# A change to a kernel

A Trainium2 kernel in raw Bass. Each change is traced through the code before it is run; then its result is given, and at the end why.

## The inputs

From the reference program:

~~~python
kernel_name = 'mk_gnn_ffn_d1_gnn_r32_6d5f16'
~~~

The reference program's inputs, by name, type and shape:

~~~text
x: float32 [3125, 256]
src: int32 [53125]
dst: int32 [53125]
L0_gnn_W1: float32 [256, 256]
L0_gnn_a1_src: float32 [4, 64]
L0_gnn_a1_dst: float32 [4, 64]
L0_gnn_b1: float32 [256]
L0_gnn_ln_g: float32 [256]
L0_gnn_ln_b: float32 [256]
L0_gnn_W2: float32 [256, 256]
L0_gnn_a2_src: float32 [1, 256]
L0_gnn_a2_dst: float32 [1, 256]
L0_gnn_b2: float32 [256]
L0_ffn_Wr: float32 [256, 8]
L0_ffn_br: float32 [8]
L0_ffn_ln_g: float32 [8, 256]
L0_ffn_ln_b: float32 [8, 256]
L0_ffn_W1: float32 [8, 256, 1024]
L0_ffn_b1: float32 [8, 1024]
L0_ffn_W2: float32 [8, 1024, 256]
L0_ffn_b2: float32 [8, 256]
~~~

## The kernel

This version passes the check below. Parts that the changes do not touch are left out, as marked.

~~~python
import numpy as np
import concourse.bass as bass
from concourse import mybir
from contextlib import ExitStack
P = 128
N, D = 3125, 256
HEADS, CH = 4, 64
E_IN = 53125
LOOPS = 625
EXPERTS, HID = 8, 1024
SLOPE, EPS = 0.2, 1e-5
NT = (N + P - 1) // P
LAST = N - (NT - 1) * P
NPAD = NT * P
ROWS = (E_IN + P - 1) // P
LOOP_ROWS = (LOOPS + P - 1) // P
VIS_G = ROWS + NT - 1
VIS = 448
VC, VP = 4, VIS // 4
PAD_ROWS = ROWS + LOOP_ROWS + (VIS - VIS_G - LOOP_ROWS)
EMPTY_ROW = ROWS + LOOP_ROWS
PAD_DST = 9999
BV = 4
NB = VIS // BV
QB = 4
IT = NB // QB
AHEAD = 2
VTAB = VIS + AHEAD * BV
H1, W1T, TAB1 = HEADS, HEADS * (CH + 1), HEADS * (CH + 1) + 2 * HEADS
H2, W2T, TAB2 = 1, D + 1, D + 3
SPREAD = 60.0
MAX_TILES = (2 * N + EXPERTS * (P - 1)) // P + EXPERTS - 1
SLOT_TILES = 96
CHOICE_ROWS = 2 * NPAD
FC = HID // P
XCH = 6
BIG = 3.0e38
assert (VIS_G + LOOP_ROWS) <= VIS and VIS % (BV * QB) == 0
assert MAX_TILES + NT + 1 <= SLOT_TILES
FORCE_SORT = False
FORCE_MAX = False
def build(nc, x, src, dst, g_w1, g_a1s, g_a1d, g_b1, g_lng, g_lnb, g_w2, g_a2s, g_a2d, g_b2,
          f_wr, f_br, f_lng, f_lnb, f_w1, f_b1, f_w2, f_b2, out):
    f32, i32 = mybir.dt.float32, mybir.dt.int32
    ALU, ACT, AX = mybir.AluOpType, mybir.ActivationFunctionType, mybir.AxisListType
    RED = bass.bass_isa.ReduceOp
    ds = bass.ds
    def dram(name, shape, dt=f32):
        return nc.dram_tensor(name, shape, dt, kind="Internal").ap()
    edge_src = dram("edge_src", (PAD_ROWS * P, 1), i32)
    edge_dst = dram("edge_dst", (PAD_ROWS * P, 1), i32)
    tab1 = dram("tab1", (NPAD, TAB1))
    tab2 = dram("tab2", (NPAD, TAB2))
    xtab = dram("xtab", (NPAD, D))
    ytab = dram("ytab", (CHOICE_ROWS + P, D))
    with ExitStack() as ctx:
        def sb(name, shape, dt=f32):
            return ctx.enter_context(nc.sbuf_tensor(name, shape, dt))
        def sem(name):
            return ctx.enter_context(nc.semaphore(name))
        def sems(name, n):
            return [sem(f"{name}{k}") for k in range(n)]
        xs = sb("xs", [P, NT, D])
        tabs = sb("tabs", [P, NT, TAB1])
        acc = sb("acc", [P, NT + 1, W1T])
        G = sb("G", [P, QB * BV, TAB1])
        OH = sb("OH", [P, QB, BV, P])
        OHT = sb("OHT", [P, 2, BV * P])
        MSG = sb("MSG", [P, 2, BV, W1T])
        src_v = sb("src_v", [P, VTAB], i32)
        dst_v = sb("dst_v", [P, VTAB])
        tile_v = sb("tile_v", [1, VTAB], i32)
        IDX = sb("IDX", [P, QB, BV], i32)
        ident = sb("ident", [P, P])
        ones = sb("ones", [P, P])
        upper = sb("upper", [P, P])
        iota_p = sb("iota_p", [P, P])
        iota_i = sb("iota_i", [P, P], i32)
        part_i = sb("part_i", [P, 1], i32)
        part_f = sb("part_f", [P, 1])
        ed = sb("ed", [P, NT, HEADS])
        shift = sb("shift", [P, NT, HEADS])
        edc = sb("edc", [P, NT + 1, 2 * HEADS])
        es_mm = sb("es_mm", [P, 2 * HEADS])
        es_all = sb("es_all", [P, 2 * HEADS])
        Z = sb("Z", [P, 2, BV, 2 * HEADS])
        U = sb("U", [P, 2, BV, HEADS])
        WT = sb("WT", [P, 2, BV, HEADS])
        xn = sb("xn", [P, 2, D])
        xnT = sb("xnT", [P, 2, 2, P])
        stats = sb("stats", [P, NT, 6])
        mean = sb("mean", [P, NT])
        rstd = sb("rstd", [P, NT])
        tmp_a = sb("tmp_a", [P, NT])
        tmp_b = sb("tmp_b", [P, NT])
        var = sb("var", [P, NT])
        root = sb("root", [P, NT])
        tmp_c = sb("tmp_c", [P, NT])
        rden = sb("rden", [P, NT, HEADS])
        w1a = sb("w1a", [P, 2, D + 2 * HEADS])
        w2a = sb("w2a", [P, 2, D + 2])
        wr = sb("wr", [P, 2, EXPERTS])
        a1 = sb("a1", [P, 2, D])
        a2 = sb("a2", [P, 2, D])
        b1r = sb("b1r", [P, D])
        b2r = sb("b2r", [P, D])
        brr = sb("brr", [P, EXPERTS])
        prod = sb("prod", [P, D])
        vecs = sb("vecs", [P, P])
        cols = sb("cols", [P, 100])
        d_i = sb("d_i", [P, ROWS], i32)
        d_f = sb("d_f", [P, ROWS])
        dn_i = sb("dn_i", [P, 2], i32)
        junk = sb("junk", [P, ROWS])
        cnt = sb("cnt", [P, NT + 3])
        st = sb("st", [P, NT + 3])
        st_i = sb("st_i", [P, 2, NT], i32)
        lo_hi = sb("lo_hi", [P, 2, NT])
        nvis = sb("nvis", [P, NT])
        cum = sb("cum", [P, NT])
        off = sb("off", [P, NT])
        vnum = sb("vnum", [P, VC])
        v_i = sb("v_i", [P, VC], i32)
        ge = sb("ge", [P, VC, NT])
        vt = sb("vt", [P, VC])
        vr = sb("vr", [P, VC])
        vx = sb("vx", [P, VC])
        vy = sb("vy", [P, VC])
        row_i = sb("row_i", [P, VC], i32)
        rows_i = sb("rows_i", [P, 2, VC, P], i32)
        rows_f = sb("rows_f", [P, 2, VC, P])
        flags = sb("flags", [P, 3], i32)
        fl_f = sb("fl_f", [P, HEADS])
        bound = sb("bound", [P, NT + 1, HEADS])
        max_e = sb("max_e", [P, HEADS])
        below = sb("below", [P, NT + 2])
        limit = sb("limit", [P, NT + 2])
        start = sb("start", [P, NT + 1])
        ends = sb("ends", [P, 2], i32)
        lg = sb("lg", [P, NT, EXPERTS])
        lg2 = sb("lg2", [P, NT, EXPERTS])
        oh = sb("oh", [P, 2, NT, EXPERTS])
        ohm = sb("ohm", [P, NT, EXPERTS])
        cand = sb("cand", [P, NT, EXPERTS])
        inc = sb("inc", [P, NT, EXPERTS])
        pos_e = sb("pos_e", [P, NT, EXPERTS])
        top = sb("top", [P, 2, NT])
        first = sb("first", [P, NT])
        gate = sb("gate", [P, 2, NT])
        valid = sb("valid", [P, NT])
        iota_m8 = sb("iota_m8", [P, EXPERTS])
        pos = sb("pos", [P, 2, NT])
        pos_i = sb("pos_i", [P, 2, NT], i32)
        pa = sb("pa", [P, 2, NT])
        pb = sb("pb", [P, 2, NT])
        pai = sb("pai", [P, 2, NT], i32)
        pbi = sb("pbi", [P, 2, NT], i32)
        cid = sb("cid", [P, 2, NT])
        cid_i = sb("cid_i", [P, 2, NT], i32)
        ohb = sb("ohb", [P, 2, P])
        oha = sb("oha", [P, 2, SLOT_TILES])
        nt_i = sb("nt_i", [P, EXPERTS], i32)
        ntf = sb("ntf", [P, EXPERTS])
        ecum = sb("ecum", [P, EXPERTS])
        ebase = sb("ebase", [P, EXPERTS])
        etab = sb("etab", [P, 2, EXPERTS], i32)
        slot_f = sb("slot_f", [P, SLOT_TILES])
        slot_e = sb("slot_e", [P, SLOT_TILES])
        slot_g = sb("slot_g", [P, SLOT_TILES], i32)
        slot_s = sb("slot_s", [P, SLOT_TILES], i32)
        gi = sb("gi", [P, 1], i32)
        si = sb("si", [P, 1], i32)
        fw1 = sb("fw1", [P, 2, 2, HID])
        fw2 = sb("fw2", [P, 2, FC, D])
        fb2 = sb("fb2", [P, 2, D])
        g_flat = G[:, :, :].rearrange("p s c -> p (s c)")
        m_flat = MSG[:, :, :, :].rearrange("p a k c -> p (a k c)")
        xg = m_flat[:, 0:D]
        xeT = m_flat[:, D:2 * D].rearrange("p (k n) -> p k n", k=2)
        ys = m_flat[:, 2 * D:3 * D]
        hid = OHT[:, :, :].rearrange("p a (f n) -> p (a f) n", n=P)
        YL = g_flat[:, 0:4 * D].rearrange("p (s c) -> p s c", s=2)
        yo = g_flat[:, 4 * D:6 * D].rearrange("p (s c) -> p s c", s=2)
        yo2 = g_flat[:, 6 * D:8 * D].rearrange("p (s c) -> p s c", s=2)
        bank = [ctx.enter_context(nc.psum_tensor(f"bank{k}", [P, 512], f32)) for k in range(8)]
        HB = (0, 1, 4, 5)
        s_x = sems("x_loaded", 5)
        s_dst = sem("dst_loaded")
        s_dn = sem("dst_next_loaded")
        s_copy = sem("edges_copied")
        s_w = sem("graph_weights_loaded")
        s_vec = sem("vectors_loaded")
        s_pool = sem("pool_constants")
        s_zero = sem("tail_zeroed")
        s_dve = sem("dve_chain")
        s_cnt = sem("counts_ready")
        s_starts = sem("starts_summed")
        s_rows = sem("visit_rows_ready")
        s_tilt = sem("visit_tiles_on_one_row")
        s_rg = sem("edge_rows_gathered")
        s_rf = sem("edge_rows_as_float")
        s_rT = sem("edge_rows_transposed")
        s_vtab = sem("visit_tables_ready")
        s_vecT = sem("vectors_transposed")
        s_xn = sem("xn_ready")
        s_T = sem("tile_transposed")
        s_TS = sem("transposed_tile_in_sbuf")
        s_H = sem("tile_projected")
        s_HS = sem("projection_in_sbuf")
        s_HE = sem("scores_in_sbuf")
        s_tabw = sem("table_written")
        s_mm = sem("local_extremes")
        s_ar = sem("global_extremes")
        s_shift = sem("shifts_ready")
        s_oh = sem("onehot_ready")
        s_ohT = sem("onehot_transposed")
        s_ohS = sem("onehot_T_in_sbuf")
        s_look = sem("destination_scores_looked_up")
        s_u = sem("exponents_ready")
        s_exp = sem("weights_ready")
        s_msg = sem("messages_ready")
        s_idx = sem("indices_ready")
        s_grant = sem("gather_granted")
        s_sum = sem("messages_summed")
        s_acc = sem("sums_accumulated")
        s_g = sems("row_gathered", QB * BV)
        s_lg = sem("logits_ready")
        s_gx = sem("gate_exponent_ready")
        s_ge = sem("gate_exp_done")
        s_ohm = sem("choices_ready")
        s_pre = sem("ranks_ready")
        s_ob = sem("slot_onehot_ready")
        s_om = sem("slot_onehot_used")
        s_slot = sem("slots_ready")
        s_xt = sems("tokens_written", 2)
        s_fw = sems("expert_weights_loaded", 2)
        s_fwu = sem("expert_weights_used")
        s_gi = sem("token_indices_ready")
        s_gig = sem("token_gather_granted")
        s_xg = sem("tokens_gathered")
        s_xT = sem("tokens_transposed")
        s_xe = sem("expert_input_ready")
        s_h = sem("hidden_ready")
        s_hg = sem("hidden_activated")
        s_y = sem("expert_output_ready")
        s_ys = sem("expert_output_in_sbuf")
        s_sc = sem("results_scattered")
        s_yl = sems("results_loaded", 2)
        s_o = sem("output_ready")
        s_st = sems("output_stored", 2)
        s_var = sem("variances_ready")
        s_root = sem("roots_ready")
        s_ph = sem("phase_over")
        s_flag = sem("flags_ready")
        s_below = sem("edges_before_summed")
        s_src = sem("sources_loaded")
        s_sort = sem("sort_chain")
        s_place = sem("edge_place_ready")
        s_moved = sem("edge_moved")
        s_mi = sems("max_source_ready", 2)
        s_mg = sems("max_row_gathered", 2)
        s_md = sems("max_operands_ready", 2)
        s_mt = sems("max_scores_spread", 2)
        s_mc = sems("max_chain", 2)
        class Chain:
            def __init__(self, eng, sem_):
                self.eng, self.sem, self.n, self.i = eng, sem_, 0, None
            def link(self, ins):
                self.n += 1
                ins.then_inc(self.sem, 1)
                at = self.n if self.i is None else self.i * self.per + (self.n - self.first * self.per)
                self.eng.wait_ge(self.sem, at)
            def enter(self, i, first, per):
                self.i, self.first, self.per, self.start = i, first, per, self.n
            def leave(self, passes):
                assert self.n - self.start == self.per, (self.n - self.start, self.per)
                self.n = self.start + self.per * passes
                self.i = None
        def for_tiles(eng, body, chain=None, per=0):
            body(0, 0)
            body(1, 1)
            with eng.Fori(1, NT // 2) as j:
                if chain:
                    chain.enter(j, 1, 2 * per)
                t = j * 2
                body(t, 0)
                body(t + 1, 1)
            if chain:
                chain.leave(NT // 2 - 1)
            body(NT - 1, 0)
        def after(eng, sem_, value):
            if not isinstance(value, int) or value > 0:
                eng.wait_ge(sem_, value)
        def ring(eng, sem_, base, t):
            if not isinstance(t, int) or t >= 2:
                eng.wait_ge(sem_, base + t - 1)
        def for_tiles_but_last(eng, body):
            body(0, 0)
            body(1, 1)
            with eng.Fori(1, NT // 2) as j:
                t = j * 2
                body(t, 0)
                body(t + 1, 1)
        def skewed(eng, lead, follow):
            lead(0, 0)
            lead(1, 1)
            follow(0, 0)
            lead(2, 0)
            follow(1, 1)
            with eng.Fori(1, NT // 2) as j:
                t = j * 2
                lead(t + 1, 1)
                follow(t, 0)
                lead(t + 2, 0)
                follow(t + 1, 1)
            follow(NT - 1, 0)
        block = ctx.enter_context(nc.Block())
        @block.sync
        def _(sp):
            sp.dma_start(d_i[:, :], dst[0:ROWS, :].rearrange("r c -> (r c)").rearrange("(p j) -> p j", p=P)).then_inc(s_dst, 16)
            for c in range(NT // XCH):
                sp.dma_start(xs[:, c * XCH:(c + 1) * XCH, :],
                             x[c * XCH * P:(c + 1) * XCH * P, :].rearrange("(t p) d -> p t d", p=P)).then_inc(s_x[c], 16)
            sp.wait_ge(s_zero, 2)
            sp.dma_start(xs[0:LAST, NT - 1, :], x[(NT - 1) * P:N, :]).then_inc(s_x[4], 16)
            for c in range(2):
                sp.dma_start(fw1[:, c, :, :], f_w1[c].rearrange("(k p) n -> p k n", p=P)).then_inc(s_fw[c], 16)
                sp.dma_start(fw2[:, c, :, :], f_w2[c].rearrange("(k p) n -> p k n", p=P)).then_inc(s_fw[c], 16)
                sp.dma_start(fb2[:, c, :], f_b2[c:c + 1, :].partition_broadcast(P)).then_inc(s_fw[c], 16)
            for layer, (tab, width) in enumerate(((tab1, TAB1), (tab2, TAB2))):
                def write_tab(t):
                    sp.wait_ge(s_HS, layer * NT + t + 1)
                    sp.wait_ge(s_HE, layer * NT + t + 1)
                    sp.dma_start(tab[ds(t * P, P), :], tabs[:, t, 0:width]).then_inc(s_tabw, 16)
                with sp.Fori(0, NT) as t:
                    write_tab(t)
            def write_tokens(t, s):
                sp.wait_ge(s_xn, 2 * NT + t + 1)
                sp.dma_start(xtab[ds(t * P, P), :], xn[:, s, :]).then_inc(s_xt[s], 16)
            for_tiles(sp, write_tokens)
            with sp.Fori(1, EXPERTS // 2) as j:
                for c in range(2):
                    e = j * 2 + c
                    sp.wait_ge(s_fwu, e - 1)
                    sp.dma_start(fw1[:, c, :, :], f_w1[ds(e, 1)].rearrange("o (k p) n -> p (o k) n", p=P)).then_inc(s_fw[c], 16)
                    sp.dma_start(fw2[:, c, :, :], f_w2[ds(e, 1)].rearrange("o (k p) n -> p (o k) n", p=P)).then_inc(s_fw[c], 16)
                    sp.dma_start(fb2[:, c, :], f_b2[ds(e, 1), :].partition_broadcast(P)).then_inc(s_fw[c], 16)
            sp.wait_ge(s_ph, 5)
            ypair = ytab[0:CHOICE_ROWS, :].rearrange("(n k) d -> n (k d)", k=2)
            def load(t, s):
                ring(sp, s_o, 0, t)
                sp.dma_start(YL[:, s, :], ypair[ds(t * P, P), :]).then_inc(s_yl[s], 16)
            for_tiles_but_last(sp, load)
            sp.wait_ge(s_o, NT - 2)
            sp.dma_start(YL[0:LAST, 0, :], ypair[(NT - 1) * P:N, :]).then_inc(s_yl[0], 16)
        @block.gpsimd
        def _(pool):
            pool.memset(ident[:, :], 0.0).then_inc(s_pool, 1)
            pool.memset(ones[:, :], 1.0).then_inc(s_pool, 1)
            pool.iota(iota_i[:, :], [[1, P]], base=0, channel_multiplier=0).then_inc(s_pool, 1)
            pool.iota(part_i[:, :], [[1, 1]], base=0, channel_multiplier=1).then_inc(s_pool, 1)
            pool.iota(v_i[:, :], [[VP, VC]], base=0, channel_multiplier=1).then_inc(s_pool, 1)
            pool.iota(cid_i[:, :, :], [[1, 2], [2 * P, NT]], base=1, channel_multiplier=2).then_inc(s_pool, 1)
            pool.wait_ge(s_pool, 6)
            pool.affine_select(out=ident[:, :], in_=ident[:, :], compare_op=ALU.not_equal, fill=1.0,
                               base=0, pattern=[[-1, P]], channel_multiplier=1).then_inc(s_pool, 1)
            pool.affine_select(out=upper[:, :], in_=ones[:, :], compare_op=ALU.is_gt, fill=0.0,
                               base=0, pattern=[[1, P]], channel_multiplier=-1).then_inc(s_pool, 1)
            pool.wait_ge(s_copy, 32)
            pool.wait_ge(s_flag, 1)
            unsorted = pool.value_load(flags[0:1, 0:1], min_val=0, max_val=1)
            with pool.If(unsorted > 0):
                pool.dma_start(d_i[:, :], src[0:ROWS, :].rearrange("r c -> (r c)").rearrange("(p j) -> p j", p=P)).then_inc(s_src, 16)
                with pool.Fori(0, ROWS) as j:
                    pool.wait_ge(s_place, j + 1)
                    pool.sem_inc(s_grant, 1)
                    for k, tab in enumerate((edge_src, edge_dst)):
                        pool.indirect_dma_start(tab, bass.IndirectOffsetOnAxis(gi[:, 0:1], 0), ends[:, k:k + 1], None
                                                ).then_inc(s_moved, 16)
                pool.wait_ge(s_moved, 32 * ROWS)
            pool.wait_ge(s_rows, 1)
            for k, tab in enumerate((edge_src, edge_dst)):
                for c in range(VC):
                    pool.indirect_dma_start(rows_i[0:VP, k, c, :], None, tab.rearrange("(r c) o -> r (c o)", c=P),
                                            bass.IndirectOffsetOnAxis(row_i[0:VP, c:c + 1], 0)).then_inc(s_rg, 16)
            for layer, (tab, width, heads) in enumerate(((tab1, TAB1, H1), (tab2, TAB2, H2))):
                pool.wait_ge(s_mm, layer + 1)
                pool.partition_all_reduce(es_all[:, 0:2 * heads], es_mm[:, 0:2 * heads], P, RED.max).then_inc(s_ar, 1)
                pool.wait_ge(s_tabw, 16 * NT * (layer + 1))
                pool.wait_ge(s_flag, layer + 2)
                wide = pool.value_load(flags[0:1, layer + 1:layer + 2], min_val=0, max_val=1)
                with pool.If(wide > 0):
                    with pool.Fori(0, VIS) as n:
                        pool.wait_ge(s_mi[layer], n + 1)
                        pool.sem_inc(s_grant, 1)
                        pool.indirect_dma_start(G[:, 0, 0:width], None, tab, bass.IndirectOffsetOnAxis(gi[:, 0:1], 0)
                                                ).then_inc(s_mg[layer], 16)
                with pool.Fori(0, IT) as i:
                    for q in range(QB):
                        pool.wait_ge(s_idx, i * QB + (layer * NB + q + 1))
                        pool.sem_inc(s_grant, 1)
                        for k in range(BV):
                            pool.indirect_dma_start(G[:, q * BV + k, 0:width], None, tab,
                                                    bass.IndirectOffsetOnAxis(IDX[:, q, k:k + 1], 0)
                                                    ).then_inc(s_g[q * BV + k], 16)
            pool.wait_ge(s_xt[0], 16 * (NT // 2 + 1))
            pool.wait_ge(s_xt[1], 16 * (NT // 2))
            pool.wait_ge(s_slot, 1)
            pool.indirect_dma_start(ytab, bass.IndirectOffsetOnAxis(si[:, 0:1], 0), ys, None).then_inc(s_sc, 16)
            def gather_tokens(n):
                pool.wait_ge(s_gi, n + 1)
                pool.sem_inc(s_gig, 1)
                pool.indirect_dma_start(xg, None, xtab, bass.IndirectOffsetOnAxis(gi[:, 0:1], 0)).then_inc(s_xg, 16)
            with pool.Fori(0, EXPERTS // 2) as j:
                for c in range(2):
                    e = j * 2 + c
                    n_e = pool.value_load(etab[0:1, 0, ds(e, 1)], min_val=1, max_val=NT)
                    b_e = pool.value_load(etab[0:1, 1, ds(e, 1)], min_val=0, max_val=MAX_TILES)
                    gather_tokens(b_e + e)
                    with pool.Fori(0, n_e) as i:
                        gather_tokens(b_e + e + i + 1)
                        pool.wait_ge(s_ys, b_e + i + 2)
                        pool.sem_inc(s_gig, 1)
                        pool.indirect_dma_start(ytab, bass.IndirectOffsetOnAxis(si[:, 0:1], 0), ys, None
                                                ).then_inc(s_sc, 16)
        @block.scalar
        def _(act):
            act.dma_start(edge_src.rearrange("(r c) o -> r (c o)", c=P), src).then_inc(s_copy, 16)
            act.dma_start(edge_dst.rearrange("(r c) o -> r (c o)", c=P), dst).then_inc(s_copy, 16)
            act.wait_ge(s_zero, 2)
            act.dma_start(dn_i[0:P - 1, :], dst[0:ROWS, :].rearrange("r c -> (r c)").rearrange("(p j) -> p j", p=P)[1:P, 0:2]).then_inc(s_dn, 16)
            act.dma_start(w1a[:, :, 0:D], g_w1.rearrange("(k p) n -> p k n", p=P)).then_inc(s_w, 16)
            for k, a in enumerate((g_a1s, g_a1d)):
                act.dma_start(a1[:, k, :], a.rearrange("h c -> (h c)").unsqueeze(0).partition_broadcast(P)).then_inc(s_w, 16)
            act.dma_start(w2a[:, :, 0:D], g_w2.rearrange("(k p) n -> p k n", p=P)).then_inc(s_w, 16)
            for k, a in enumerate((g_a2s, g_a2d)):
                act.dma_start(a2[:, k, :], a.partition_broadcast(P)).then_inc(s_w, 16)
            act.dma_start(wr[:, :, :], f_wr.rearrange("(k p) n -> p k n", p=P)).then_inc(s_w, 16)
            act.dma_start(b1r[:, :], g_b1.unsqueeze(0).partition_broadcast(P)).then_inc(s_w, 16)
            act.dma_start(b2r[:, :], g_b2.unsqueeze(0).partition_broadcast(P)).then_inc(s_w, 16)
            act.dma_start(brr[:, :], f_br.unsqueeze(0).partition_broadcast(P)).then_inc(s_w, 16)
            r = 0
            for v in (f_b1, f_lng, f_lnb):
                n = v.shape[0] * v.shape[1] // P
                act.dma_start(vecs[r:r + n, :], v.rearrange("e (c p) -> (e c) p", p=P)).then_inc(s_vec, 16)
                r += n
            for v in (g_lng, g_lnb):
                act.dma_start(vecs[r:r + 2, :], v.rearrange("(c p) -> c p", p=P)).then_inc(s_vec, 16)
                r += 2
            def roots(n):
                act.wait_ge(s_var, n)
                act.activation(root[:, :], tmp_a[:, :], ACT.Sqrt).then_inc(s_root, 1)
            for layer, heads in enumerate((H1, H2)):
                nb = layer * NT
                roots(layer + 1)
                def put_T(t, s):
                    act.wait_ge(s_T, nb + t + 1)
                    ring(act, s_H, nb, t)
                    psT = bank[s][:, 0:D].rearrange("p (k n) -> p k n", k=2)
                    if layer == 0:
                        act.activation(xnT[:, s, :, :], psT, ACT.Copy).then_inc(s_TS, 1)
                    else:
                        for k in range(2):
                            ins = act.activation(xnT[:, s, k, :], psT[:, k, :], ACT.Relu,
                                                 scale=cols[:, 96 + k:97 + k], bias=cols[:, 98 + k:99 + k])
                        ins.then_inc(s_TS, 1)
                def put_H(t, s):
                    act.wait_ge(s_HE, nb + t + 1)
                    if layer == 0:
                        row = tabs[:, t, 0:W1T].rearrange("p (h c) -> p h c", c=CH + 1)[:, :, 0:CH]
                        act.activation(row, bank[2 + s][:, 0:D].rearrange("p (h c) -> p h c", c=CH), ACT.Copy).then_inc(s_HS, 1)
                    else:
                        act.activation(tabs[:, t, 0:D], bank[2 + s][:, 0:D], ACT.Copy).then_inc(s_HS, 1)
                if layer == 1:
                    act.wait_ge(s_vecT, 2)
                    act.wait_ge(s_tabw, 16 * NT)
                skewed(act, put_T, put_H)
                def put_onehot_T(i, q, ahead):
                    b = i * QB + (layer * (NB + AHEAD) + q + ahead)
                    act.wait_ge(s_ohT, b + 1)
                    after(act, s_look, b - 1)
                    act.activation(OHT[:, (q + ahead) % 2, :], bank[(q + ahead) % 2][:, :], ACT.Copy).then_inc(s_ohS, 1)
                def put_indices(i, q, col):
                    act.activation(IDX[:, q, :], src_v[:, ds(col, BV)] if not isinstance(col, int) else src_v[:, col:col + BV],
                                   ACT.Copy).then_inc(s_idx, 1)
                def step(i, q):
                    put_onehot_T(i, q, AHEAD)
                    act.wait_ge(s_u, i * QB + (layer * NB + q + 1))
                    act.activation(WT[:, q % 2, :, 0:heads], U[:, q % 2, :, 0:heads], ACT.Exp).then_inc(s_exp, 1)
                if layer == 0:
                    act.wait_ge(s_vtab, 1)
                after(act, s_msg, layer * NB)
                for q in range(3):
                    put_indices(0, q, q * BV)
                for b in range(AHEAD):
                    put_onehot_T(0, 0, b)
                def body(i, last=False, first=False):
                    for q in range(QB):
                        step(i, q)
                        if not (last and q > 0):
                            if not (first and q == 0):
                                act.wait_ge(s_msg, i * QB + (layer * NB + q))
                            elif layer == 1:
                                pass
                            put_indices(i, (q + 3) % QB, i * (QB * BV) + (q + 3) * BV)
                body(0, first=True)
                with act.Fori(1, IT - 1) as i:
                    body(i)
                body(IT - 1, last=True)
            roots(3)
            roots(4)
            def put_T3(t, s):
                act.wait_ge(s_T, 2 * NT + t + 1)
                ring(act, s_H, 2 * NT, t)
                act.activation(xnT[:, s, :, :], bank[s][:, 0:D].rearrange("p (k n) -> p k n", k=2), ACT.Copy).then_inc(s_TS, 1)
            for_tiles(act, put_T3)
            act.wait_ge(s_gx, 1)
            act.activation(gate[:, 1, :], first[:, :], ACT.Exp).then_inc(s_ge, 1)
            act.wait_ge(s_slot, 1)
            with act.Fori(0, EXPERTS // 2) as j:
                for c in range(2):
                    e = j * 2 + c
                    n_e = act.value_load(etab[0:1, 0, ds(e, 1)], min_val=1, max_val=NT)
                    b_e = act.value_load(etab[0:1, 1, ds(e, 1)], min_val=0, max_val=MAX_TILES)
                    with act.Fori(0, n_e) as i:
                        for f in range(FC):
                            if f % 2 == 0:
                                act.wait_ge(s_h, (b_e + i) * (FC // 2) + (f // 2 + 1))
                            act.activation(hid[:, f, :], bank[HB[f // 2]][:, (f % 2) * P:(f % 2 + 1) * P], ACT.Gelu,
                                           bias=cols[:, ds(e * FC + f, 1)]).then_inc(s_hg, 1)
            def store(t, s):
                act.wait_ge(s_o, t + 1)
                act.dma_start(out[ds(t * P, P), :], yo2[:, s, :]).then_inc(s_st[s], 16)
            for_tiles_but_last(act, store)
            act.wait_ge(s_o, NT)
            act.dma_start(out[(NT - 1) * P:N, :], yo2[0:LAST, 0, :]).then_inc(s_st[0], 16)
            act.wait_ge(s_st[0], 16 * (NT // 2 + 1))
            act.wait_ge(s_st[1], 16 * (NT // 2))
        @block.tensor
        def _(pe):
            pe.wait_ge(s_pool, 8)
            pe.wait_ge(s_cnt, 1)
            pe.matmul(bank[4][:, 0:NT + 3], ones[:, :], cnt[:, :], start=True, stop=True).then_inc(s_starts, 1)
            pe.matmul(bank[3][:, 0:NT + 1], upper[:, :], cnt[:, 0:NT + 1], start=True, stop=True).then_inc(s_below, 1)
            pe.wait_ge(s_vec, 16 * 5)
            pe.transpose(bank[5][:, 0:100], vecs[0:100, :], ident[0:100, 0:100]).then_inc(s_vecT, 1)
            pe.wait_ge(s_rows, 1)
            for c in range(VC):
                ins = pe.matmul(bank[4][0:1, c * VP:(c + 1) * VP], vt[0:VP, c:c + 1], ident[0:VP, 0:VP], start=True, stop=True)
            ins.then_inc(s_tilt, 1)
            pe.wait_ge(s_rf, 1)
            for k in range(2):
                for c in range(VC):
                    ins = pe.transpose(bank[6 + k][:, c * VP:(c + 1) * VP], rows_f[0:VP, k, c, :], ident[0:VP, 0:VP])
            ins.then_inc(s_rT, 1)
            def node_phase(ph, rhs, width):
                nb = ph * NT
                def T(t, s):
                    pe.wait_ge(s_xn, nb + t + 1)
                    ring(pe, s_TS, nb, t)
                    for k in range(2):
                        ins = pe.transpose(bank[s][:, k * P:(k + 1) * P], xn[:, s, k * P:(k + 1) * P], ident[:, :])
                    ins.then_inc(s_T, 1)
                def Hm(t, s):
                    pe.wait_ge(s_TS, nb + t + 1)
                    if ph < 2:
                        ring(pe, s_HS, nb, t)
                    ring(pe, s_HE, nb, t)
                    for k in range(2):
                        ins = pe.matmul(bank[2 + s][:, 0:width], xnT[:, s, k, :], rhs[:, k, :], start=(k == 0), stop=(k == 1))
                    ins.then_inc(s_H, 1)
                skewed(pe, T, Hm)
            for layer, (rhs, heads, width) in enumerate(((w1a, H1, W1T), (w2a, H2, W2T))):
                node_phase(layer, rhs, D + 2 * heads)
                def transpose_onehot(i, q, ahead):
                    b = i * QB + (layer * (NB + AHEAD) + q + ahead)
                    pe.wait_ge(s_oh, b + 1)
                    after(pe, s_ohS, b - 1)
                    for k in range(BV):
                        ins = pe.transpose(bank[(q + ahead) % 2][:, k * P:(k + 1) * P], OH[:, (q + ahead) % QB, k, :], ident[:, :])
                    ins.then_inc(s_ohT, 1)
                def look_up(i, q, ahead):
                    b = i * QB + (layer * (NB + AHEAD) + q + ahead)
                    pe.wait_ge(s_ohS, b + 1)
                    if not (isinstance(i, int) and i * QB + q + ahead < 2):
                        pe.wait_ge(s_u, i * QB + (layer * NB + q + ahead - 1))
                    for k in range(BV):
                        col = i * (QB * BV) + ((q + ahead) * BV + k)
                        ti = pe.value_load(tile_v[0:1, ds(col, 1)] if not isinstance(col, int) else tile_v[0:1, col:col + 1],
                                           min_val=0, max_val=NT)
                        ins = pe.matmul(bank[2 + (q + ahead) % 2][:, k * 2 * HEADS:(k + 1) * 2 * HEADS],
                                        OHT[:, (q + ahead) % 2, k * P:(k + 1) * P], edc[:, ds(ti, 1), :],
                                        start=True, stop=True)
                    ins.then_inc(s_look, 1)
                def sum_messages(i, q):
                    b = i * QB + (layer * NB + q)
                    pe.wait_ge(s_msg, b + 1)
                    for k in range(BV):
                        after(pe, s_acc, (b - 1) * BV + k + 1)
                        pe.matmul(bank[4 + k][:, 0:width], OH[:, q, k, :], MSG[:, q % 2, k, 0:width],
                                  start=True, stop=True).then_inc(s_sum, 1)
                pe.wait_ge(s_flag, layer + 2)
                wide = pe.value_load(flags[0:1, layer + 1:layer + 2], min_val=0, max_val=1)
                with pe.If(wide > 0):
                    with pe.Fori(0, VIS) as n:
                        pe.wait_ge(s_md[layer], n + 1)
                        pe.transpose(bank[0][:, 0:P], OH[:, 0, 0, :], ident[:, :])
                        pe.matmul(bank[1][:, 0:heads * P], ones[:, :], OHT[:, 0, 0:heads * P], start=True, stop=True
                                  ).then_inc(s_mt[layer], 1)
                pe.wait_ge(s_shift, layer + 1)
                for b in range(AHEAD):
                    transpose_onehot(0, 0, b)
                look_up(0, 0, 0)
                def body(i):
                    for q in range(QB):
                        transpose_onehot(i, q, AHEAD)
                        look_up(i, q, 1)
                        sum_messages(i, q)
# ... lines 619 to 624 left out
            m = ohm[:, :, :].rearrange("p t e -> p (t e)")
            pe.matmul(bank[4][:, 0:NT * EXPERTS], upper[:, :], m, start=True, stop=True)
            pe.matmul(bank[5][:, 0:NT * EXPERTS], ones[:, :], m, start=True, stop=True).then_inc(s_pre, 1)
            def place(n, s, t_first, t_last):
                pe.wait_ge(s_ob, n + 1)
                pe.matmul(bank[6][:, 0:SLOT_TILES], ohb[:, s, :], oha[:, s, :], start=t_first, stop=t_last).then_inc(s_om, 1)
            place(0, 0, True, False)
            place(1, 1, False, False)
            with pe.Fori(1, NT - 1) as t:
                for k in range(2):
                    place(t * 2 + k, k, False, False)
            place(2 * NT - 2, 0, False, False)
            place(2 * NT - 1, 1, False, True)
            def tokens_T(n):
                pe.wait_ge(s_xg, (n + 1) * 16)
                for k in range(2):
                    ins = pe.transpose(bank[2][:, k * P:(k + 1) * P], xg[:, k * P:(k + 1) * P], ident[:, :])
                ins.then_inc(s_xT, 1)
# ... lines 643 to 667 left out
        def _(v):
# ... lines 669 to 692 left out
                def move(j):
                    v.tensor_copy(gi[:, :], place[:, ds(j, 1)] if not isinstance(j, int) else place[:, j:j + 1])
                    v.tensor_copy(ends[:, 0:1], d_i[:, ds(j, 1)])
                    v.tensor_copy(ends[:, 1:2], d_f[:, ds(j, 1)]).then_inc(s_place, 1)
# ... lines 697 to 701 left out
            def true_maxima(layer, heads, wt):
# ... lines 703 to 705 left out
                spread = OHT[:, 0, 0:heads * P].rearrange("p (h e) -> p h e", h=heads)
                with v.Fori(0, VIS) as n:
                    mc.enter(n, 0, 5)
                    v.tensor_copy(gi[:, :], src_v[:, ds(n, 1)]).then_inc(s_mi[layer], 1)
                    v.tensor_scalar(OH[:, 0, 0, :], iota_p[:, :], dst_v[:, ds(n, 1)], None, ALU.is_equal)
                    v.wait_ge(s_mg[layer], n * 16 + 16)
                    for h in range(heads):
                        ins = v.tensor_scalar(spread[:, h, :], ident[:, :], G[:, 0, wt + h:wt + h + 1], None, ALU.mult)
                    mc.link(ins)
                    v.sem_inc(s_md[layer], 1)
                    v.wait_ge(s_mt[layer], n + 1)
                    mc.link(v.tensor_scalar(OHT[:, 1, 0:P], bank[0][:, 0:P], 1e30, -1e30, ALU.mult, ALU.add))
                    mc.link(v.tensor_tensor(spread, bank[1][:, 0:heads * P].rearrange("p (h e) -> p h e", h=heads),
# ... lines 719 to 722 left out
                    mc.link(v.tensor_tensor(b, b, max_e[:, 0:heads], ALU.max))
                mc.leave(VIS)
            v.memset(dn_i[:, :], PAD_DST).then_inc(s_zero, 1)
            v.memset(xs[:, NT - 1, :], 0.0).then_inc(s_zero, 1)
# ... lines 727 to 746 left out
            link(v.tensor_tensor(fl_f[:, 0:1], st[:, NT + 1:NT + 2], st[:, NT + 2:NT + 3], ALU.add))
            link(v.tensor_scalar(flags[:, 0:1], fl_f[:, 0:1], -1.0 if FORCE_SORT else 0.0, None, ALU.is_gt))
            v.sem_inc(s_flag, 1)
            unsorted = v.value_load(flags[0:1, 0:1], min_val=0, max_val=1)
# ... lines 751 to 794 left out
            v.wait_ge(s_tilt, 1)
            v.tensor_copy(tile_v[0:1, 0:VIS], bank[4][0:1, 0:VIS])
            v.wait_ge(s_rg, 16 * 2 * VC)
            v.tensor_copy(rows_f[0:VP, 0, :, :], rows_i[0:VP, 0, :, :])
# ... lines 799 to 802 left out
            v.wait_ge(s_rT, 1)
            v.tensor_copy(src_v[:, 0:VIS], bank[6][:, 0:VIS])
            link(v.tensor_copy(dst_v[:, 0:VIS], bank[7][:, 0:VIS]))
            v.sem_inc(s_vtab, 1)
            def combine():
                m0, m1 = stats[:, :, 1], stats[:, :, 4]
                v.tensor_tensor(tmp_a[:, :], stats[:, :, 2], stats[:, :, 5], ALU.add)
                v.tensor_tensor(tmp_b[:, :], m0, m1, ALU.subtract)
                link(v.tensor_tensor(mean[:, :], m0, m1, ALU.add))
                v.tensor_scalar(mean[:, :], mean[:, :], 0.5, None, ALU.mult)
                link(v.tensor_tensor(tmp_b[:, :], tmp_b[:, :], tmp_b[:, :], ALU.mult))
                link(v.tensor_scalar(tmp_b[:, :], tmp_b[:, :], 0.25, None, ALU.mult))
                link(v.scalar_tensor_tensor(var[:, :], tmp_a[:, :], 1.0 / D, tmp_b[:, :], ALU.mult, ALU.add))
            def inverse_root(n):
                link(v.tensor_scalar(tmp_a[:, :], var[:, :], EPS, None, ALU.add))
                v.sem_inc(s_var, 1)
                v.wait_ge(s_root, n)
                link(v.reciprocal(rstd[:, :], root[:, :]))
                link(v.tensor_tensor(tmp_c[:, :], rstd[:, :], rstd[:, :], ALU.mult))
                link(v.tensor_tensor(tmp_c[:, :], tmp_c[:, :], tmp_a[:, :], ALU.mult))
                link(v.tensor_scalar(tmp_c[:, :], tmp_c[:, :], -0.5, 1.5, ALU.mult, ALU.add))
                link(v.tensor_tensor(rstd[:, :], rstd[:, :], tmp_c[:, :], ALU.mult))
            def normalise(ph, source):
                def one(t, s):
                    ring(v, s_T, ph * NT, t)
                    v.tensor_scalar(xn[:, s, :], source(t), mean[:, ds(t, 1)], rstd[:, ds(t, 1)],
                                    ALU.subtract, ALU.mult).then_inc(s_xn, 1)
                return one
            def scores_out(ph, heads):
                def one(t, s):
                    v.wait_ge(s_H, ph * NT + t + 1)
                    wt = W1T if heads == H1 else W2T
                    v.tensor_copy(tabs[:, t, wt:wt + heads], bank[2 + s][:, D:D + heads])
                    v.tensor_scalar(tabs[:, t, wt + heads:wt + 2 * heads], bank[2 + s][:, D:D + heads], SLOPE, None, ALU.mult)
                    v.tensor_copy(ed[:, t, 0:heads], bank[2 + s][:, D + heads:D + 2 * heads]).then_inc(s_HE, 1)
                return one
            def shifts(layer, heads, wt):
# ... lines 840 to 848 left out
                link(v.tensor_reduce(fl_f[:, 0:1], fl_f[:, 0:heads], AX.X, ALU.max))
                link(v.tensor_scalar(flags[:, layer + 1:layer + 2], fl_f[:, 0:1], -1.0 if FORCE_MAX else SPREAD, None, ALU.is_gt))
                v.sem_inc(s_flag, 1)
                wide = v.value_load(flags[0:1, layer + 1:layer + 2], min_val=0, max_val=1)
# ... lines 853 to 861 left out
            def edge_loop(layer, heads, wt):
                v.wait_ge(s_vtab, 1)
                def onehot(i, q, ahead):
                    col = i * (QB * BV) + (q + ahead) * BV
                    b = i * QB + (layer * NB + q + ahead)
                    if not (isinstance(i, int) and i * QB + q + ahead < QB):
                        v.wait_ge(s_sum, (b - QB + 1) * BV)
                    cols_ = dst_v[:, ds(col, BV)] if not isinstance(col, int) else dst_v[:, col:col + BV]
                    v.tensor_tensor(OH[:, (q + ahead) % QB, :, :], cols_.unsqueeze(2).broadcast_to([P, BV, P]),
                                    iota_p[:, :].unsqueeze(1).broadcast_to([P, BV, P]), ALU.is_equal).then_inc(s_oh, 1)
                def accumulate(i, q, ks=range(BV)):
                    for k in ks:
                        col = i * (QB * BV) + (q * BV + k)
                        ti = v.value_load(tile_v[0:1, ds(col, 1)] if not isinstance(col, int) else tile_v[0:1, col:col + 1],
                                          min_val=0, max_val=NT)
                        n = i * (QB * BV) + (layer * VIS + q * BV + k)
                        v.wait_ge(s_sum, n + 1)
                        after(v, s_acc, n)
                        a = acc[:, ds(ti, 1), 0:wt].rearrange("p o c -> p (o c)")
                        v.tensor_tensor(a, a, bank[4 + k][:, 0:wt], ALU.add).then_inc(s_acc, 1)
                def step(i, q, first=False):
                    onehot(i, q, AHEAD)
                    h, b = q % 2, i * QB + (layer * NB + q)
# ... lines 885 to 915 left out
                accumulate(IT - 1, QB - 1)
                v.wait_ge(s_acc, (layer + 1) * VIS)
            def row_stats(source, tiles=range(NT)):
                with v.Fori(tiles[0], tiles[-1] + 1) as t:
                    ins = v.bn_stats(stats[:, t, :], source(t))
# ... lines 921 to 943 left out
            def o1_row(t):
                return acc[:, ds(t, 1), :].rearrange("p o (h c) -> p (o h) c", c=CH + 1)[:, :, 0:CH]
# ... lines 946 to 952 left out
            def normalise1(t, s):
                ring(v, s_T, NT, t)
                v.tensor_scalar(xn[:, s, :].rearrange("p (h c) -> p h c", c=CH), o1_row(t), mean[:, ds(t, 1)], rstd[:, ds(t, 1)],
                                ALU.subtract, ALU.mult).then_inc(s_xn, 1)
# ... lines 957 to 976 left out
            def normalise2(t, s):
                ring(v, s_T, 2 * NT, t)
                if not isinstance(t, int) or t >= 2:
                    v.wait_ge(s_xt[s], (t - s) * 8)
                v.tensor_scalar(xn[:, s, :], xs[:, t, :], mean[:, ds(t, 1)], rstd[:, ds(t, 1)],
                                ALU.subtract, ALU.mult).then_inc(s_xn, 1)
            def logits_out(t, s):
                v.wait_ge(s_H, 2 * NT + t + 1)
                v.tensor_copy(lg[:, t, :], bank[2 + s][:, 0:EXPERTS]).then_inc(s_HE, 1)
            skewed(v, normalise2, logits_out)
            v.wait_ge(s_HE, 3 * NT)
            def over_e(a):
                return a.unsqueeze(2).broadcast_to([P, NT, EXPERTS])
# ... lines 990 to 1038 left out
            def one_place(t, k):
                n = t * 2 + k
                if not isinstance(t, int) or t >= 1:
                    v.wait_ge(s_om, n - 1)
                v.tensor_scalar(ohb[:, k, :], iota_p[:, :], pb[:, k, ds(t, 1)], None, ALU.is_equal)
                v.tensor_scalar(oha[:, k, :], iota_p[:, 0:SLOT_TILES], pa[:, k, ds(t, 1)], cid[:, k, ds(t, 1)],
                                ALU.is_equal, ALU.mult).then_inc(s_ob, 1)
# ... lines 1046 to 1061 left out
            def token_indices(g):
                v.tensor_copy(gi[:, :], slot_g[:, ds(g, 1)]).then_inc(s_gi, 1)
            def expert_input(n, e):
                v.wait_ge(s_xT, n + 1)
                for k in range(2):
                    ins = v.tensor_scalar(xeT[:, k, :], bank[2][:, k * P:(k + 1) * P], cols[:, ds(e * 2 + (64 + k), 1)],
                                          cols[:, ds(e * 2 + (80 + k), 1)], ALU.mult, ALU.add)
                ins.then_inc(s_xe, 1)
# ... lines 1070 to 1095 left out
            def one_out(t, s, j):
                v.wait_ge(s_yl[s], j * 16 + 16)
                if not isinstance(j, int) or j >= 1:
                    v.wait_ge(s_st[s], j * 16)
                r = slice(0, P)
                if isinstance(t, int) and t == NT - 1:
                    r = slice(0, LAST)
                link(v.scalar_tensor_tensor(yo[r, s, :], YL[r, s, 0:D], gate[r, 0, ds(t, 1)], xs[r, t, :], ALU.mult, ALU.add))
                v.scalar_tensor_tensor(yo2[r, s, :], YL[r, s, D:2 * D], gate[r, 1, ds(t, 1)], yo[r, s, :],
                                       ALU.mult, ALU.add).then_inc(s_o, 1)
# ... lines 1106 to 1113 left out
_INS = ['x', 'src', 'dst', 'L0_gnn_W1', 'L0_gnn_a1_src', 'L0_gnn_a1_dst', 'L0_gnn_b1', 'L0_gnn_ln_g', 'L0_gnn_ln_b',
        'L0_gnn_W2', 'L0_gnn_a2_src', 'L0_gnn_a2_dst', 'L0_gnn_b2', 'L0_ffn_Wr', 'L0_ffn_br', 'L0_ffn_ln_g',
        'L0_ffn_ln_b', 'L0_ffn_W1', 'L0_ffn_b1', 'L0_ffn_W2', 'L0_ffn_b2']
def edge_rows(a, spare, loops):
    rows = np.full((PAD_ROWS * P,), spare, a.dtype)
    rows[:E_IN] = a
    rows[ROWS * P:ROWS * P + LOOPS] = loops
    return rows.reshape(PAD_ROWS, P)
def kernel(**inputs):
    import concourse.bacc as bacc
    from concourse.bass_utils import run_bass_kernel_spmd as run
    nc = bacc.Bacc("TRN2", target_bir_lowering=False, num_devices=1)
    arrays, args = {}, []
    loops = np.arange(LOOPS)
    for name in _INS:
# ... lines 1129 to 1132 left out
        args.append(nc.dram_tensor(f"in_{name}", a.shape, mybir.dt.from_np(a.dtype), kind="ExternalInput").ap())
    out = nc.dram_tensor("out_x", (N, D), mybir.dt.float32, kind="ExternalOutput").ap()
# ... lines 1135 to 1138 left out
~~~

## The check

Each version is built for the chip and then run in the instruction-level simulator with its race detector on. The run must end, and the outputs must be finite and agree with the reference within bounds. A version can fail by a data race, a semaphore race, a deadlock, NaN or inf, wrong values, a read of memory that it has not written, or a refusal by the build. The simulator fills memory that was never written with NaN and refuses most reads of bytes that still belong to an earlier tile.

## Change 1, to the kernel above

~~~diff
--- before.py
+++ after.py
@@ -37,8 +37,8 @@
 BIG = 3.0e38
 assert (VIS_G + LOOP_ROWS) <= VIS and VIS % (BV * QB) == 0
 assert MAX_TILES + NT + 1 <= SLOT_TILES
-FORCE_SORT = False
-FORCE_MAX = False
+FORCE_SORT = True
+FORCE_MAX = True
 def build(nc, x, src, dst, g_w1, g_a1s, g_a1d, g_b1, g_lng, g_lnb, g_w2, g_a2s, g_a2d, g_b2,
           f_wr, f_br, f_lng, f_lnb, f_w1, f_b1, f_w2, f_b2, out):
     f32, i32 = mybir.dt.float32, mybir.dt.int32
@@ -395,6 +395,8 @@
                         pool.sem_inc(s_grant, 1)
                         pool.indirect_dma_start(G[:, 0, 0:width], None, tab, bass.IndirectOffsetOnAxis(gi[:, 0:1], 0)
                                                 ).then_inc(s_mg[layer], 16)
+                    pool.wait_ge(s_mg[layer], 16 * VIS)
+                    pool.wait_ge(s_mt[layer], VIS)
                 with pool.Fori(0, IT) as i:
                     for q in range(QB):
                         pool.wait_ge(s_idx, i * QB + (layer * NB + q + 1))
~~~

### Trace

1. The hunks in order.
   - Hunk 1 sets `FORCE_SORT` and `FORCE_MAX` to True. The thresholds for `flags[:, 0:1]` and `flags[:, layer+1]` become -1.0, which steers the `unsorted` and `wide` branches. Those touch `gi`, `ends`, `d_i`, `edge_src`, `edge_dst`, `G[:, 0]`, `OH[:, 0, 0]`, `OHT`, and banks 0 and 1.
   - Hunk 2 adds two gpsimd waits after the wide gather loop: `s_mg[layer]` at 16*448 = 7168 and `s_mt[layer]` at 448.

2. Do all engines choose the same branch? Pool and vector load `flags[0:1, 0:1]`; pool, tensor and vector load the layer flag. The sort flag adds two sums that should be counts, so it exceeds -1. The wide flag is the maximum of a spread whose formation is partly left out; a spread is expected to be nonnegative. Pool and PE wait for `s_flag` first, and vector sets it after a `link` wait. The choices agree.

3. Sort branch, pool side. `d_i` is reloaded with `src` under `s_src`; the trip count is ROWS = 416. At j=0 pool waits `s_place` 1, then scatters `ends[:,0:1]` and `ends[:,1:2]` through `gi`, adding 32 to `s_moved`. At j=200 it waits 201, and at j=415 it waits 416. The final wait of 32*416 = 13312 equals the increments. Could a scatter meet the earlier copy into `edge_src`? `s_copy` 32 comes first and closes it.

4. `move` writes `gi` and both columns of `ends`, with `s_place` on the last copy. Does it overwrite them under a running scatter? The calling loop is left out (sort_edges), so neither its `s_moved` waits nor the computation of `place` can be settled. Row gathers follow pool's full `s_moved` wait, so DRAM is complete before `rows_i` is filled.

5. Max branch, n=0. Vector writes `gi`, `s_mi` becomes 1, and pool gathers `G[:,0]`. Vector waits `s_mg` 16, reads G into `spread`, links, and raises `s_md` to 1. PE transposes OH to bank 0, multiplies into bank 1, and `s_mt` becomes 1. Vector then reads both banks. At n=1 `gi` is rewritten only after `s_mg` 16. At n=224 the waits are `s_mi` 225, `s_mg` 3600, `s_mt` 225; at n=447 they are 448, 7168, 448. Only one gather is in flight, so 16 partial increments from two DMAs cannot mix.

6. Does PE overwrite banks 0 or 1 while vector reads them? The reads are linked, and PE's next writes need the next `s_md`. After n=447 PE waits for `s_shift`. Could ScalarE still be reading bank 0 or 1 from `put_T`? `Hm(NT-1)` waits the last `s_TS`, before this branch. Its later `put_H` reads touch banks 2 and 3 only. No collision here.

7. Does `mc.enter(n, 0, 5)` match? Visible links are the spread, the OHT mask, the `spread` sum and the final maximum; lines 719 to 722 are left out, with room for the fifth. Nothing printed contradicts five.

8. Widths: heads=4 gives `OHT[:, 0, 0:512]` and 512 fp32 columns, exactly one bank. Heads=1 gives 128. PE reads only the part vector wrote, and `OH[:,0,0,:]` is written before the linked spread. The mask maps 1 to 0 and 0 to -1e30, both finite.

9. Why do the new waits matter? ScalarE posts `s_idx` for block 0 without waiting for the maxima, so pool could otherwise gather into `G[:,0]` during vector's last read. Now `s_mt` 448 implies `s_md` 448, which follows the linked G read. Can this wait hang? PE needs `s_md` 448, which needs only `s_mg` 7168 from gathers already issued. No cycle. Vector never waits on pool past that point in the loop.

10. Layer 1 reuses OHT and OH. ScalarE's look-ahead block 113 writes `OHT[:,1]`, but it precedes its layer 1 `s_TS`, and vector reaches the maxima after the `s_H` values depending on those. PE's `look_up` reads of OHT also precede that node phase. `G[:,0]` readers are earlier on vector, before layer 1's `s_mi`. Each layer has its own `s_mi`, `s_mg`, `s_md`, `s_mt` and `s_mc`, so counts restart at zero.

11. Values: sorting an ordered list should keep it equivalent, and a true maximum is a valid softmax shift. The initial `bound` and nodes without edges sit in left-out lines.

12. Forecast: no visible fault. The riskiest access is block 0's gather into `G[:,0]` after the wide loop, closed by `pool.wait_ge(s_mt[layer], VIS)`. Remaining risk is in the hidden sort and maxima lines.

Verdict before the run: it passes the check (chance of passing: 83 in 100).

### Result

The version passed the check.

## Why change 1 passed

A near version failed with a data race:

~~~text
RaceCondition: Single-core race (core 0)
WRITE(G) without proper synchronization with prior op WRITE(G) that updates max_row_gathered0 to 7168, but this WRITE only waited on max_row_gathered0 >= 7152. Both are SDMA packets (numbered per (queue, engine) ring, over the whole run, in the order their producers registered them): prior is packets on SWDGE queue 0 (qPoolDynamic) engines 0,1,2,3,4,5,6,7,8,9,10,11,12,13,14,15 (#1288 on engine 0); current is packets on SWDGE queue 0 (qPoolDynamic) engines 0,1,2,3,4,5,6,7,8,9,10,11,12,13,14,15 (#1289 on engine 0): same ring (engine 0), but no packet from #1288 up to (not including) #1289 carrie [cut]
[cut]
~~~

From that version to this one:

~~~diff
--- before.py
+++ after.py
@@ -396,4 +396,6 @@
                         pool.indirect_dma_start(G[:, 0, 0:width], None, tab, bass.IndirectOffsetOnAxis(gi[:, 0:1], 0)
                                                 ).then_inc(s_mg[layer], 16)
+                    pool.wait_ge(s_mg[layer], 16 * VIS)
+                    pool.wait_ge(s_mt[layer], VIS)
                 with pool.Fori(0, IT) as i:
                     for q in range(QB):
~~~

The place most easily broken is the handover of `G[:, 0]` from the maxima loop to the edge loop. ScalarE posts the first `s_idx` with no wait on the maxima, so `pool.wait_ge(s_idx, ...)` does not hold the first edge gather back.

In the near version, the last thing pool waits for in the wide loop is `s_mi[layer]` at 448. Vector posts that after waiting for the previous gather, `s_mg` at 16*447 = 7152. The message says the same: the prior WRITE(G) raises `max_row_gathered0` to 7168, but the later one has waited only for 7152. The later write is likely the first block's `G[:, q * BV + k, 0:width]` with q = k = 0; the message does not name the source line.

The added `pool.wait_ge(s_mg[layer], 16 * VIS)` waits for exactly 7168 and orders the two writes. The added `pool.wait_ge(s_mt[layer], VIS)` also covers vector's last read of `G[:, 0]`, since `s_mt` 448 needs `s_md` 448, raised after the linked read.

The deciding rule is in the message and in the Trainium skill's DMA page: a shared queue or engine does not order two DMAs, and the completion semaphore at its full count does.

On a chip. No chip run of this version is shown, and a pass in the simulator leaves that open.

The trace in hindsight. The forecast was right. Step 9 decided it: it found the early `s_idx`, the reuse of `G[:,0]` and the chain from `s_mt` 448 back to the read. It argued only from the read. The message names the write against write, which the same chain also orders because vector's read follows `s_mg` 7168. Step 12 credits the `s_mt` wait alone, although the `s_mg` wait closes the reported pair directly.

The counts 416, 13312, 3600, 7168 and look-ahead block 113 recount correctly.

Steps 2, 4, 7 and 11 rested partly on left-out lines. The pass settles, for this input in the simulator, the doubts about `s_moved` ordering, the fifth link and the initial `bound`.

To carry over. When a change makes a rarely taken DMA loop run, compare the last completion count the issuing engine has waited for with the loop's final count before the next DMA reuses the buffer. Check as well that the last reader of that buffer has finished.
